# A change to a kernel

A Trainium2 kernel in Tile for eight cores. Each change is traced through the code before it is run; then its result is given, and at the end why.

## The inputs

From the reference program:

~~~python
kernel_name = 'mk_decoder_postln_d1_seqx_r8_d47cce'
~~~

The reference program's inputs, by name, type and shape, before any split over the cores:

~~~text
x: bfloat16 [16, 128, 256]
ctx_512: bfloat16 [16, 128, 64]
L0_xattn_Wq: bfloat16 [256, 256]
L0_xattn_Wkv_expand: bfloat16 [512, 64]
L0_xattn_Wout: bfloat16 [256, 256]
L0_ffn_gate_w: bfloat16 [256, 32]
L0_ffn_w_gate: bfloat16 [32, 256, 96]
L0_ffn_w_up: bfloat16 [32, 256, 96]
L0_ffn_w_down: bfloat16 [32, 96, 256]
~~~

## The kernel

This version passes the check below. Lines that stand in the diff are not repeated here, as marked.

~~~python
import ml_dtypes
import numpy as np
import concourse.bass as bass
from concourse import mybir
from concourse.masks import make_identity
BF = mybir.dt.bfloat16
F32 = mybir.dt.float32
ALU = mybir.AluOpType
ACTF = mybir.ActivationFunctionType
AX = mybir.AxisListType
PSUM = bass.MemoryType.PSUM
EPS = 1e-5
def input_shard_spec():
    return {
        "x": (("core_a", "core_b", "hbm"), None, None),
        "ctx_512": (("core_a", "core_b", "hbm"), None, None),
    }
def _token_of_partition():
    p = np.arange(128)
    return (p // 64) * 64 + 2 * (p % 32) + (p // 32) % 2
def _pack(parts):
    off, cols, n = {}, [], 0
    for k, v in parts.items():
        off[k] = (n, v.shape[1])
        n += v.shape[1]
        cols.append(v)
    return np.concatenate(cols, 1).astype(ml_dtypes.bfloat16), off
def _constants():
    tok = _token_of_partition()
    p = np.arange(128)
    vone = np.repeat(p[:, None] // 32 == np.arange(4)[None, :], 2, 1).astype(float)
    wrong = np.zeros((128, 2, 4, 2))
    for half in range(2):
        wrong[:, :, :, half] = (1e30 * (tok % 2 != half))[:, None, None]
    tri = np.zeros((128, 129))
    tri[:, :128] = tok[:, None] < tok[None, :]
    tri[:, 128] = 1.0
    sel = np.zeros((128, 4, 128))
    for g in range(4):
        sel[p % 32 == g, g] = 1.0
    eb = np.zeros((128, 8, 4, 32))
    for e in range(32):
        eb[e, e // 4, e % 4] = 1.0
    causal = np.where(p[None, :] > tok[:, None], -1e30, 0.0)
    turned = [np.stack([np.roll(v, -32 * d, axis=0) for d in range(4)], 1) for v in (causal, causal.T)]
    first = {
        "vone": vone,
        "wrong": wrong.reshape(128, -1),
        "turned": turned[0].reshape(128, -1),
        "turnedT": turned[1].reshape(128, -1),
    }
    second = {
        "sel": sel.reshape(128, -1),
        "tri": tri,
        "eb": eb.reshape(128, -1),
# ... lines 56 to 63 stand in the diff
    gw, wgate, wup, wdown = (ins["L0_ffn_" + k] for k in ("gate_w", "w_gate", "w_up", "w_down"))
    ENG = mybir.EngineType
    packs, hm_np = _constants()
    cdram = [nc.inline_tensor(p, name=f"cpack{i}") for i, (p, _) in enumerate(packs)]
    hdram = nc.inline_tensor(hm_np, name="hpack")
    pref = np.zeros((8, 2, 16), np.float32)
    for r in range(8):
        for b in range(2):
            pref[r, b, : 2 * r + b] = 1.0
    pdram = nc.inline_tensor(pref.reshape(8, 32), name="ppack")
    with (
        tc.sbuf_pool(name="const", bufs=1) as cp,
        tc.psum_pool(name="ps", bufs=1) as pp,
    ):
        uid = [0]
        def bank(k, shape, dtype=F32):
            uid[0] += 1
            return pp.tile(shape, dtype, name=f"ps{uid[0]}", offset=2048 * k)
        def sb(shape, dtype, name):
            return cp.tile(shape, dtype, name=name)
        xn = [sb([128, 256], BF, f"xn{b}") for b in range(2)]
        xp = [sb([128, 256], BF, f"xp{b}") for b in range(2)]
        xv = [sb([128, 4, 256], BF, f"xv{b}") for b in range(2)]
        cpk = [sb(list(p.shape), BF, f"cpk{i}") for i, (p, _) in enumerate(packs)]
        ctxs = sb([128, 2, 64], BF, "ctxs")
        wkvn = sb([128, 4, 64], BF, "wkvn")
        wqn = sb([128, 2, 256], BF, "wqn")
        won = sb([128, 2, 256], BF, "won")
        gws = sb([128, 2, 32], BF, "gws")
        hm = sb([128, 2], F32, "hm")
        ident_t = sb([128, 128], BF, "ident")
        ident = ident_t[:]
        nc.sync.dma_start(out=xn[0][:], in_=x[0])
# ... lines 97 to 123 stand in the diff
        nc.gpsimd.dma_start(
            out=prf[:].rearrange("e b t -> e (b t)"),
            in_=pdram[bass.ds(pid, 1), :].to_broadcast([32, 32]),
        )
        wgs = sb([128, 2, 3072], BF, "wgs")
        wus = sb([128, 2, 3072], BF, "wus")
        wds = sb([128, 8, 3, 256], BF, "wds")
        for q in range(2):
            e0 = q * 16
            for ws, wd in ((wgs, wgate), (wus, wup)):
                for c in range(2):
                    nc.sync.dma_start(
                        out=ws[:, c, e0 * 96 : e0 * 96 + 1536].rearrange("p (e i) -> p e i", i=96),
                        in_=wd[e0 : e0 + 16].rearrange("e (p c) i -> c p e i", c=2)[c],
                    )
        nc.sync.dma_start(
            out=wds[:].rearrange("p t k h -> p t (k h)"),
            in_=wdown[:, :, :].rearrange("e i h -> (e i h)").rearrange("(t p f) -> p t f", t=8, p=128),
        )
        def C(i, name, p=128):
            o, w = packs[i][1][name]
            return cpk[i][:p, o : o + w]
        turned = [C(0, n).rearrange("p (d k) -> p d k", d=4) for n in ("turned", "turnedT")]
        def add_mask(banks, which, order):
            for g in range(4):
# ... lines 149 to 155 stand in the diff
                        start=True,
                        stop=False,
                        tile_position=(m * 32, g * 32),
# ... lines 159 to 200 stand in the diff
                for d in range(4):
# ... lines 202 to 208 stand in the diff
                            start=True,
                            stop=True,
# ... lines 211 to 245 stand in the diff
                            start=True,
# ... lines 247 to 270 stand in the diff
        negm = [sb([128, 128], BF, f"negm{b}") for b in range(2)]
        for b in range(2):
            nc.gpsimd.memset(negm[b][:], 0.0)
# ... lines 274 to 335 stand in the diff
                        start=ic == 0,
# ... lines 337 to 428 stand in the diff
        mx = sb([128, 2, 8], F32, "mx")
        lm = sb([128, 2, 32], F32, "lm")
# ... lines 431 to 482 stand in the diff
        h3 = [sb([128, 8, 3, 128], BF, f"h3_{b}") for b in range(2)]
        silu_n = [0]
        def experts_up(b):
            h2f = h2[b][:].rearrange("p t k f -> p (t k f)")
            for j in range(6):
                kg, ku = ((0, 1), (2, 3))[silu_n[0] % 2]
                silu_n[0] += 1
                pg = bank(kg, [128, 4, 128])
                pu = bank(ku, [128, 4, 128])
                for w, pt in ((wgs, pg), (wus, pu)):
# ... lines 493 to 507 stand in the diff
            with tc.collective(replica_groups=[list(range(8))], shared_outs=[call[:]], sems=1) as cc:
                (recv,) = cc.sems
                inc = cc.remote_dma_broadcast_einops(
# ... lines 511 to 548 stand in the diff
                    .unsqueeze(2)
                    .to_broadcast([128, 2, 3, 128]),
                    ALU.mult,
# ... lines 552 to 570 stand in the diff
                inc = cc.remote_dma_broadcast_einops(
                    every[:], mine[:], remote_sem=recv, repeat="R p f -> S p R f"
                )
                cc.wait_inc(recv, inc, acquire=[every[:]])
            for s in range(2):
# ... lines 576 to 596 stand in the diff
~~~

## The check

Each version is built for the chip and then run in the instruction-level simulator with its race detector on. The run must end, and the outputs must be finite and agree with the reference within bounds. A version can fail by a data race, a semaphore race, a deadlock, NaN or inf, wrong values, a read of memory that it has not written, or a refusal by the build. The simulator fills memory that was never written with NaN and refuses most reads of bytes that still belong to an earlier tile. Tile gives a tile its slot at its first write; tiles of one tag take their slots in the order in which the code first writes them, while other ready work may be reordered; a deadlock over slots is found when the kernel is built.

## Change 1, to the kernel above

~~~diff
--- before.py
+++ after.py
@@ -56,8 +56,17 @@
     }
     hm = (p[:, None] // 16 % 2 == np.arange(2)[None, :]).astype(np.float32)
     return [_pack(q) for q in (first, second)], hm
+class _InOrder:
+    def __init__(self, tc, engine):
+        self._tc, self._engine = tc, engine
+    def __getattr__(self, name):
+        call = getattr(self._engine, name)
+        def issue(*args, **kwargs):
+            return self._tc.keep_in_program_order(call(*args, **kwargs))
+        return issue
 def kernel(tc, ins, outs):
     nc = tc.nc
+    pe, act, dve = (_InOrder(tc, e) for e in (nc.tensor, nc.scalar, nc.vector))
     out = outs[0]
     x, ctx = ins["x"], ins["ctx_512"]
     wq, wkv, wo = ins["L0_xattn_Wq"], ins["L0_xattn_Wkv_expand"], ins["L0_xattn_Wout"]
@@ -97,27 +106,28 @@
         nc.scalar.preload_act_table_set("natural_log_exp_and_others")
         make_identity(nc, ident)
         nc.gpsimd.dma_start(out=hm[:], in_=hdram[:, :])
+        mhalf = sb([128, 1], F32, "mhalf")
+        nc.gpsimd.memset(mhalf[:], -0.5)
+        epst = sb([128, 1], F32, "epst")
+        nc.gpsimd.memset(epst[:], EPS)
         nc.sync.dma_start(out=xn[1][:], in_=x[1])
         nc.scalar.dma_start(out=ctxs[:], in_=ctx[:, :, :].rearrange("b s c -> s b c"))
         nc.scalar.dma_start(out=wkvn[:], in_=wkv[:, :].rearrange("(a p) c -> p a c", p=128))
-        def load_xv(b):
-            v = x[b].rearrange("(s j par) c -> j s (par c)", s=2, par=2)
+        nc.sync.dma_start(out=wqn[:], in_=wq[:, :].rearrange("(a p) c -> p a c", p=128))
+        nc.scalar.dma_start(out=won[:], in_=wo[:, :].rearrange("(a p) c -> p a c", p=128))
+        nc.sync.dma_start(out=cpk[0][:], in_=cdram[0][:, :])
+        for b in range(2):
             for m in range(4):
                 nc.sync.dma_start(
-                    out=xv[b][m * 32 : m * 32 + 32, :, :].rearrange("j (s p) c -> j s (p c)", s=2), in_=v
-                )
-        def load_xp(b, eng):
+                    out=xv[b][m * 32 : m * 32 + 32, :, :].rearrange("j (s p) c -> j s (p c)", s=2),
+                    in_=x[b].rearrange("(s j par) c -> j s (par c)", s=2, par=2),
+                )
             for s in range(2):
-                v = x[b, s * 64 : s * 64 + 64, :].rearrange("(i par) c -> par i c", par=2)
-                eng.dma_start(out=xp[b][s * 64 : s * 64 + 64, :], in_=v)
-        nc.sync.dma_start(out=cpk[0][:], in_=cdram[0][:, :])
-        load_xv(0)
-        load_xp(0, nc.gpsimd)
-        nc.sync.dma_start(out=wqn[:], in_=wq[:, :].rearrange("(a p) c -> p a c", p=128))
-        load_xv(1)
-        load_xp(1, nc.gpsimd)
+                nc.gpsimd.dma_start(
+                    out=xp[b][s * 64 : s * 64 + 64, :],
+                    in_=x[b, s * 64 : s * 64 + 64, :].rearrange("(i par) c -> par i c", par=2),
+                )
         nc.sync.dma_start(out=cpk[1][:], in_=cdram[1][:, :])
-        nc.sync.dma_start(out=won[:], in_=wo[:, :].rearrange("(a p) c -> p a c", p=128))
         nc.sync.dma_start(out=gws[:], in_=gw[:, :].rearrange("(p c) e -> p c e", c=2))
         pid = nc.gpsimd.partition_id()
         prf = sb([32, 2, 16], F32, "prf")
@@ -149,7 +159,7 @@
                 for r in order:
                     m = (r + g) % 4
                     rows = slice(m * 32, m * 32 + 32)
-                    nc.tensor.matmul(
+                    pe.matmul(
                         banks[r][g * 32 : g * 32 + 32].rearrange("p o h k -> p (o h) k"),
                         ident[rows, rows],
                         turned[which][rows, (g - m) % 4].unsqueeze(1).to_broadcast([32, 4, 128]),
@@ -159,42 +169,41 @@
                     )
         sel = C(1, "sel").rearrange("p (h k) -> p h k", h=4)
         eb = C(1, "eb", 32).rearrange("e (t f) -> e t f", t=8)
-        mhalf = sb([128, 1], F32, "mhalf")
-        nc.gpsimd.memset(mhalf[:], -0.5)
-        epst = sb([128, 1], F32, "epst")
-        nc.gpsimd.memset(epst[:], EPS)
         def layernorm(z, o, tag, on_act):
+            yield
             st = sb([128, 6], F32, "st" + tag)
-            nc.vector.bn_stats(st[:], z)
+            dve.bn_stats(st[:], z)
             ag = sb([128, 2], F32, "ag" + tag)
-            nc.vector.bn_aggr(ag[:], st[:])
+            dve.bn_aggr(ag[:], st[:])
             rs = sb([128, 1], F32, "rs" + tag)
+            yield
             if on_act:
                 ln = sb([128, 1], F32, "ln" + tag)
-                nc.scalar.activation(ln[:], ag[:, 1:2], ACTF.Ln, bias=epst[:])
-                last_exp.append(nc.scalar.activation(rs[:], ln[:], ACTF.Exp, scale=-0.5))
+                act.activation(ln[:], ag[:, 1:2], ACTF.Ln, bias=epst[:])
+                act.activation(rs[:], ln[:], ACTF.Exp, scale=-0.5)
             else:
                 ve = sb([128, 1], F32, "ve" + tag)
-                nc.vector.tensor_scalar(ve[:], ag[:, 1:2], EPS, None, ALU.add)
+                dve.tensor_scalar(ve[:], ag[:, 1:2], EPS, None, ALU.add)
                 nc.gpsimd.tensor_tensor(rs[:], ve[:], mhalf[:], ALU.pow)
-            nc.vector.tensor_scalar(o, z, ag[:, 0:1], rs[:], ALU.subtract, ALU.mult)
+            yield
+            dve.tensor_scalar(o, z, ag[:, 0:1], rs[:], ALU.subtract, ALU.mult)
         x1n = [None, None]
-        last_exp = []
         def tokens(g):
             return slice(g // 2 * 64 + g % 2, g // 2 * 64 + g % 2 + 63, 2)
         def self_attention(b):
             k0 = 4 * b
             pxt = bank(k0, [128, 2, 128], BF)
             for c in range(2):
-                nc.tensor.transpose(pxt[:, c, :], xn[b][:, c * 128 : c * 128 + 128], ident)
+                pe.transpose(pxt[:, c, :], xn[b][:, c * 128 : c * 128 + 128], ident)
             xT = sb([128, 2, 128], BF, f"xT{b}")
             for par in range(2):
-                nc.scalar.activation(
+                act.activation(
                     xT[:].rearrange("p c (i r) -> p c i r", r=2)[:, :, :, par],
                     pxt[:].rearrange("p c (i r) -> p c i r", r=2)[:, :, :, par],
                     ACTF.Copy,
                     scale=hm[:, par : par + 1],
                 )
+            yield
             s1 = bank(k0, [128, 4, 512])
             s1v = s1[:, :, 0:64].rearrange("p m (c j) -> p m c j", c=2)
             for c in range(2):
@@ -202,7 +211,7 @@
                     for g in range(4):
                         m = (g + d) % 4
                         v = xT[m * 32 : m * 32 + 32, c, tokens(g)]
-                        nc.tensor.matmul(
+                        pe.matmul(
                             s1[g * 32 : g * 32 + 32, m, c * 32 : c * 32 + 32],
                             v,
                             v,
@@ -211,35 +220,37 @@
                             tile_position=(m * 32, g * 32),
                         )
             m1 = sb([128, 4, 2], F32, f"m1{b}")
-            nc.vector.tensor_reduce(m1[:], s1v, AX.X, ALU.max)
+            dve.tensor_reduce(m1[:], s1v, AX.X, ALU.max)
+            yield
             s1s = sb([128, 2, 4, 32], F32, f"s1s{b}")
-            nc.vector.tensor_tensor(
+            dve.tensor_tensor(
                 s1s[:].rearrange("p c m j -> p m c j"),
                 s1v,
                 m1[:].unsqueeze(3).to_broadcast([128, 4, 2, 32]),
                 ALU.subtract,
             )
+            yield
             p1t = sb([128, 256], BF, f"p1t{b}")
-            last_exp.append(
-                nc.scalar.activation(p1t[:], s1s[:].rearrange("p c m j -> p (c m j)"), ACTF.Exp, scale=0.25)
-            )
+            act.activation(p1t[:], s1s[:].rearrange("p c m j -> p (c m j)"), ACTF.Exp, scale=0.25)
             ppt = bank(k0, [128, 2, 128], BF)
             for c in range(2):
-                nc.tensor.transpose(ppt[:, c, :], p1t[:, c * 128 : c * 128 + 128], ident)
+                pe.transpose(ppt[:, c, :], p1t[:, c * 128 : c * 128 + 128], ident)
+            yield
             pT = sb([128, 2, 128], BF, f"pT{b}")
-            nc.scalar.copy(pT[:], ppt[:])
+            act.copy(pT[:], ppt[:])
+            yield
             o1 = bank(k0, [128, 4, 512])
             den = o1[:, 1, 256:272].rearrange("p (m c h) -> p m c h", m=4, c=2)
-            nc.tensor.matmul(
+            pe.matmul(
                 den.rearrange("p m c h -> p (m c h)"), ident, C(0, "wrong"), start=True, stop=False
             )
             for c in range(2):
-                nc.tensor.matmul(den[:, :, c, :], pT[:, c, :], C(0, "vone"), start=False, stop=c == 1)
+                pe.matmul(den[:, :, c, :], pT[:, c, :], C(0, "vone"), start=False, stop=c == 1)
             for c in range(2):
                 for d in range(4):
                     for g in range(4):
                         m = (g + d) % 4
-                        nc.tensor.matmul(
+                        pe.matmul(
                             o1[g * 32 : g * 32 + 32, m, c * 32 : c * 32 + 32],
                             pT[m * 32 : m * 32 + 32, c, g * 32 : g * 32 + 32],
                             xv[b][m * 32 : m * 32 + 32, g, c * 128 + m * 32 : c * 128 + m * 32 + 32],
@@ -247,24 +258,26 @@
                             stop=True,
                             tile_position=(m * 32, g * 32),
                         )
+            yield
             r1 = sb([128, 4, 4], F32, f"r1{b}")
-            nc.vector.reciprocal(r1[:], den.rearrange("p m c h -> p m (c h)"))
+            dve.reciprocal(r1[:], den.rearrange("p m c h -> p m (c h)"))
             a1 = sb([128, 4, 4, 16], F32, f"a1{b}")
-            nc.vector.tensor_tensor(
+            dve.tensor_tensor(
                 a1[:],
                 o1[:, :, 0:64].rearrange("p m (q f) -> p m q f", q=4),
                 r1[:].unsqueeze(3).to_broadcast([128, 4, 4, 16]),
                 ALU.mult,
             )
             z1 = sb([128, 256], F32, f"z1{b}")
-            nc.vector.tensor_tensor(
+            dve.tensor_tensor(
                 z1[:].rearrange("p (c m f) -> p c m f", c=2, m=4),
                 a1[:].rearrange("p m (c h) f -> p c m (h f)", c=2),
                 xp[b][:].rearrange("p (c m f) -> p c m f", c=2, m=4),
                 ALU.add,
             )
             x1n[b] = sb([128, 256], BF, f"x1n{b}")
-            layernorm(z1[:], x1n[b][:], f"1{b}", True)
+            yield from layernorm(z1[:], x1n[b][:], f"1{b}", True)
+            yield
         kb = sb([128, 2, 2, 2, 128], BF, "kb")
         vaug = sb([128, 2, 16, 17], BF, "va")
         nc.gpsimd.memset(vaug[:, :, :, 16:17], 1.0)
@@ -274,62 +287,73 @@
         wqT = sb([128, 2, 256], BF, "wqT")
         woT = sb([128, 2, 256], BF, "woT")
         kvT = {}
-        def transposed_weight(wn, wt, k):
+        def weight_transposes(wn, k):
             pt = bank(k, [128, 2, 256], BF)
             for ic in range(2):
                 for oc in range(2):
-                    nc.tensor.transpose(
+                    pe.transpose(
                         pt[:, ic, oc * 128 : oc * 128 + 128], wn[:, oc, ic * 128 : ic * 128 + 128], ident
                     )
-            nc.scalar.copy(wt[:], pt[:])
-        def prep_kv_weights():
+            return pt
+        def prep():
             p0 = bank(4, [64, 2, 128], BF)
             for b in range(2):
-                nc.tensor.transpose(p0[:, b, :], ctxs[:, b, :], ident)
+                pe.transpose(p0[:, b, :], ctxs[:, b, :], ident)
             ctxT = sb([64, 256], BF, "ctxT")
-            nc.scalar.copy(ctxT[:], p0[:].rearrange("p b k -> p (b k)"))
+            act.copy(ctxT[:], p0[:].rearrange("p b k -> p (b k)"))
             p1 = bank(5, [64, 4, 128], BF)
             for a in range(4):
-                nc.tensor.transpose(p1[:, a, :], wkvn[:, a], ident)
+                pe.transpose(p1[:, a, :], wkvn[:, a], ident)
             wkvT = sb([64, 512], BF, "wkvT")
-            nc.scalar.copy(wkvT[:], p1[:].rearrange("p a f -> p (a f)"))
-            kvT["c"], kvT["w"] = ctxT, wkvT
-        def prep_kv():
-            ctxT, wkvT = kvT["c"], kvT["w"]
+            dve.tensor_copy(wkvT[:], p1[:].rearrange("p a f -> p (a f)"))
+            yield
             pk = bank(6, [128, 2, 256])
             for oc in range(2):
-                nc.tensor.matmul(
+                pe.matmul(
                     pk[:, oc, :], wkvT[:, oc * 128 : oc * 128 + 128], ctxT[:], start=True, stop=True
                 )
+            pv = bank(7, [128, 2, 256])
+            for b in range(2):
+                pe.matmul(
+                    pv[:, b, :], ctxT[:, b * 128 : b * 128 + 128], wkvT[:, 256:512], start=True, stop=True
+                )
+            yield
             for half in range(2):
-                nc.scalar.activation(
+                act.activation(
                     kb[:, :, half].rearrange("p o b k -> p o (b k)"),
                     pk[:],
                     ACTF.Copy,
                     scale=hm[:, half : half + 1],
                 )
-            pv = bank(7, [128, 2, 256])
-            for b in range(2):
-                nc.tensor.matmul(
-                    pv[:, b, :], ctxT[:, b * 128 : b * 128 + 128], wkvT[:, 256:512], start=True, stop=True
-                )
-            nc.scalar.copy(
+                yield
+            act.copy(
                 vaug[:, :, :, 0:16].rearrange("p b h c -> p (b h) c"),
                 pv[:].rearrange("p b (h c) -> p (b h) c", h=16),
             )
+            yield
+            ptq = weight_transposes(wqn, 4)
+            dve.tensor_copy(wqT[:], ptq[:])
+            yield
+            pto = weight_transposes(won, 5)
+            act.copy(woT[:], pto[:])
+            yield
         x2n = [None, None]
         x2T = [sb([128, 2, 128], BF, f"x2T{b}") for b in range(2)]
         def cross_attention(b):
             k0 = 4 * b
             px1 = bank(k0, [128, 2, 128], BF)
             for c in range(2):
-                nc.tensor.transpose(px1[:, c, :], x1n[b][:, c * 128 : c * 128 + 128], ident)
+                pe.transpose(px1[:, c, :], x1n[b][:, c * 128 : c * 128 + 128], ident)
             x1T = sb([128, 2, 128], BF, f"x1T{b}")
-            nc.scalar.copy(x1T[:], px1[:])
-            pq = bank(k0 + 1, [128, 2, 128])
+            act.copy(x1T[:], px1[:])
+            order = (1, 2, 3, 0)
+            s2 = {r: bank(k0 + r, [128, 2, 2, 128]) for r in (1, 2, 3)}
+            add_mask(s2, 0, (1, 2, 3))
+            yield
+            pq = bank(k0, [128, 2, 128])
             for oc in range(2):
                 for ic in range(2):
-                    nc.tensor.matmul(
+                    pe.matmul(
                         pq[:, oc, :],
                         wqT[:, ic, oc * 128 : oc * 128 + 128],
                         x1T[:, ic, :],
@@ -337,92 +361,112 @@
                         stop=ic == 1,
                     )
             qT = sb([128, 2, 128], BF, f"qT{b}")
-            nc.scalar.copy(qT[:], pq[:])
-            s2 = [bank(k0 + r, [128, 2, 2, 128]) for r in range(4)]
-            add_mask(s2, 0, (2, 3, 1, 0))
-            for oc in range(2):
-                for r in range(4):
-                    rows = slice(r * 32, r * 32 + 32)
-                    nc.tensor.matmul(
-                        s2[r][:, oc],
-                        qT[rows, oc, :],
-                        kb[rows, oc, :, b, :],
-                        start=False,
-                        stop=oc == 1,
-                        tile_position=(r * 32, 0),
-                    )
-            for r in range(4):
-                nc.vector.tensor_reduce(
+            act.copy(qT[:], pq[:])
+            yield
+            for rs in ((1, 2, 3), (0,)):
+                if rs == (0,):
+                    s2[0] = bank(k0, [128, 2, 2, 128])
+                    add_mask(s2, 0, rs)
+                for oc in range(2):
+                    for r in rs:
+                        rows = slice(r * 32, r * 32 + 32)
+                        pe.matmul(
+                            s2[r][:, oc],
+                            qT[rows, oc, :],
+                            kb[rows, oc, :, b, :],
+                            start=False,
+                            stop=oc == 1,
+                            tile_position=(r * 32, 0),
+                        )
+            yield
+            for r in order:
+                dve.tensor_reduce(
                     negm[b][:, r * 32 : r * 32 + 4].rearrange("p (o h) -> p o h", o=2),
                     s2[r][:],
                     AX.X,
                     ALU.max,
                     negate=True,
                 )
+                yield
+            s3 = {}
+            def masked_scores(rs):
+                for r in rs:
+                    s3[r] = bank(k0 + r, [128, 2, 2, 128])
+                add_mask(s3, 1, rs)
+                for j in range(4):
+                    for r in rs:
+                        rows = slice(r * 32, r * 32 + 32)
+                        pe.matmul(
+                            s3[r][:, j // 2, j % 2, :],
+                            kb[rows, j // 2, j % 2, b, :],
+                            qT[rows, j // 2, :],
+                            start=False,
+                            stop=False,
+                            tile_position=(r * 32, 0),
+                        )
+            def less_max(rs):
+                for j in range(4):
+                    for r in rs:
+                        rows = slice(r * 32, r * 32 + 32)
+                        pe.matmul(
+                            s3[r][:, j // 2, j % 2, :],
+                            sel[rows, j, :],
+                            nmT[rows, :],
+                            start=False,
+                            stop=j == 3,
+                            tile_position=(r * 32, 0),
+                        )
+            masked_scores((1, 2, 3))
+            yield
             pm = bank(k0, [128, 128], BF)
-            nc.tensor.transpose(pm[:], negm[b][:], ident)
+            pe.transpose(pm[:], negm[b][:], ident)
             nmT = sb([128, 128], BF, f"nmT{b}")
-            nc.vector.tensor_copy(nmT[:], pm[:])
-            s3 = [bank(k0 + r, [128, 2, 2, 128]) for r in range(4)]
-            order = (1, 2, 3, 0)
-            add_mask(s3, 1, order)
-            for j in range(4):
-                for r in order:
-                    rows = slice(r * 32, r * 32 + 32)
-                    nc.tensor.matmul(
-                        s3[r][:, j // 2, j % 2, :],
-                        kb[rows, j // 2, j % 2, b, :],
-                        qT[rows, j // 2, :],
-                        start=False,
-                        stop=False,
-                        tile_position=(r * 32, 0),
-                    )
-            for j in range(4):
-                for r in order:
-                    rows = slice(r * 32, r * 32 + 32)
-                    nc.tensor.matmul(
-                        s3[r][:, j // 2, j % 2, :],
-                        sel[rows, j, :],
-                        nmT[rows, :],
-                        start=False,
-                        stop=j == 3,
-                        tile_position=(r * 32, 0),
-                    )
+            dve.tensor_copy(nmT[:], pm[:])
+            yield
+            less_max((1, 2, 3))
+            masked_scores((0,))
+            less_max((0,))
+            yield
             o2 = bank(k0 + 1, [128, 16, 17])
             for r in order:
                 et = sb([128, 4, 128], BF, f"et{b}{r}")
-                last_exp.append(
-                    nc.scalar.activation(et[:], s3[r][:].rearrange("p o h q -> p (o h) q"), ACTF.Exp, scale=0.25)
-                )
+                act.activation(et[:], s3[r][:].rearrange("p o h q -> p (o h) q"), ACTF.Exp, scale=0.25)
                 for j in range(4):
                     head = j // 2 * 8 + 2 * r + j % 2
-                    nc.tensor.matmul(
+                    pe.matmul(
                         o2[:, head, :], et[:, j, :], vaug[:, b, head, :], start=True, stop=True
                     )
+                if r == 2:
+                    yield
+            yield
             r2 = sb([128, 16], F32, f"r2{b}")
-            nc.vector.reciprocal(r2[:], o2[:, :, 16])
+            dve.reciprocal(r2[:], o2[:, :, 16])
             a2 = sb([128, 16, 16], BF, f"a2{b}")
-            nc.vector.tensor_tensor(
+            dve.tensor_tensor(
                 a2[:], o2[:, :, 0:16], r2[:].unsqueeze(2).to_broadcast([128, 16, 16]), ALU.mult
             )
+            yield
             pa = bank(k0 + 2, [128, 2, 128], BF)
             a2f = a2[:].rearrange("p h c -> p (h c)")
             for c in range(2):
-                nc.tensor.transpose(pa[:, c, :], a2f[:, c * 128 : c * 128 + 128], ident)
+                pe.transpose(pa[:, c, :], a2f[:, c * 128 : c * 128 + 128], ident)
             aT = sb([128, 2, 128], BF, f"aT{b}")
-            nc.scalar.copy(aT[:], pa[:])
+            act.copy(aT[:], pa[:])
+            yield
             po = bank(k0 + 3, [128, 256])
             for c in range(2):
-                nc.tensor.matmul(po[:], aT[:, c, :], woT[:, c, :], start=c == 0, stop=c == 1)
+                pe.matmul(po[:], aT[:, c, :], woT[:, c, :], start=c == 0, stop=c == 1)
             z2 = sb([128, 256], F32, f"z2{b}")
-            nc.vector.tensor_tensor(z2[:], po[:], x1n[b][:], ALU.add)
+            dve.tensor_tensor(z2[:], po[:], x1n[b][:], ALU.add)
             x2 = sb([128, 256], BF, f"x2_{b}")
-            layernorm(z2[:], x2[:], f"2{b}", b == 0)
+            yield from layernorm(z2[:], x2[:], f"2{b}", b == 0)
             x2n[b] = x2
+            yield
             px2 = bank(k0 + 2, [128, 2, 128], BF)
             for c in range(2):
-                nc.tensor.transpose(px2[:, c, :], x2[:].rearrange("t (p c) -> t c p", c=2)[:, c, :], ident)
-            nc.scalar.copy(x2T[b][:], px2[:])
+                pe.transpose(px2[:, c, :], x2[:].rearrange("t (p c) -> t c p", c=2)[:, c, :], ident)
+            act.copy(x2T[b][:], px2[:])
+            yield
         cnt = sb([32, 2], F32, "cnt")
         pos = [None, None]
         ms = sb([128, 2, 32], BF, "ms")
@@ -431,52 +475,59 @@
         wt_sb = sb([32, 2, 128], BF, "wtt")
         def router(b):
             k0 = 4 * b
-            pb = bank(k0 + 3, [128, 512])
+            pb = bank(7 if b else 4, [128, 512])
             pl = pb[:, 0:32]
             for c in range(2):
-                nc.tensor.matmul(pl, x2T[b][:, c, :], gws[:, c, :], start=c == 0, stop=c == 1)
+                pe.matmul(pl, x2T[b][:, c, :], gws[:, c, :], start=c == 0, stop=c == 1)
             lg = sb([128, 32], F32, f"lg{b}")
-            nc.vector.tensor_copy(lg[:], pl)
-            nc.vector.max(mx[:, b], lg[:])
+            dve.tensor_copy(lg[:], pl)
+            yield
+            dve.max(mx[:, b], lg[:])
+            yield
             rep = sb([128, 32], F32, f"rep{b}")
-            nc.vector.match_replace(rep[:], mx[:, b], lg[:], -3e38)
-            nc.vector.tensor_tensor(ms[:, b], rep[:], lg[:], ALU.not_equal)
+            dve.match_replace(rep[:], mx[:, b], lg[:], -3e38)
+            yield
+            dve.tensor_tensor(ms[:, b], rep[:], lg[:], ALU.not_equal)
+            yield
             pps = pb[0:32, 256:385]
-            nc.tensor.matmul(pps, ms[:, b], C(1, "tri"), start=True, stop=True)
-            nc.vector.tensor_copy(cnt[:, b : b + 1], pps[:, 128:129])
+            pe.matmul(pps, ms[:, b], C(1, "tri"), start=True, stop=True)
+            dve.tensor_copy(cnt[:, b : b + 1], pps[:, 128:129])
             pos[b] = sb([32, 128], F32, f"pos{b}")
-            nc.scalar.copy(pos[b][:], pps[:, 0:128])
-            nc.vector.tensor_scalar(lm[:, b], lg[:], mx[:, b, 0:1], None, ALU.subtract)
+            act.copy(pos[b][:], pps[:, 0:128])
+            dve.tensor_scalar(lm[:, b], lg[:], mx[:, b, 0:1], None, ALU.subtract)
+            yield
         def router_weights():
             th = sb([128, 2, 32], F32, "th")
-            after_exp(nc.scalar.activation(th[:], lm[:], ACTF.Tanh, scale=0.5))
+            act.activation(th[:], lm[:], ACTF.Tanh, scale=0.5)
+            yield
             dn = sb([128, 2, 32], F32, "dn")
-            nc.vector.tensor_scalar(dn[:], th[:], -1.0, 1.0, ALU.mult, ALU.add)
+            dve.tensor_scalar(dn[:], th[:], -1.0, 1.0, ALU.mult, ALU.add)
             rd = sb([128, 2, 32], F32, "rd")
-            nc.vector.reciprocal(rd[:], dn[:])
+            yield
+            dve.reciprocal(rd[:], dn[:])
+            yield
             ee = sb([128, 2, 32], F32, "ee")
-            nc.vector.scalar_tensor_tensor(ee[:], th[:], 1.0, rd[:], ALU.add, ALU.mult)
+            dve.scalar_tensor_tensor(ee[:], th[:], 1.0, rd[:], ALU.add, ALU.mult)
+            yield
             em = sb([128, 2, 32], F32, "em")
-            nc.vector.tensor_tensor(em[:], ee[:], ms[:], ALU.mult)
+            dve.tensor_tensor(em[:], ee[:], ms[:], ALU.mult)
+            yield
             es = sb([128, 2], F32, "es")
-            nc.vector.tensor_reduce(es[:], em[:], AX.X, ALU.add)
+            dve.tensor_reduce(es[:], em[:], AX.X, ALU.add)
+            yield
             er = sb([128, 2], F32, "er")
-            nc.vector.reciprocal(er[:], es[:])
+            dve.reciprocal(er[:], es[:])
+            yield
             wr = sb([128, 2, 32], BF, "wr")
-            nc.vector.tensor_tensor(
+            dve.tensor_tensor(
                 wr[:], em[:], er[:].unsqueeze(2).to_broadcast([128, 2, 32]), ALU.mult
             )
+            yield
             pw = bank(6, [32, 2, 128], BF)
             for b in range(2):
-                nc.tensor.transpose(pw[:, b, :], wr[:, b, :], ident)
-            nc.scalar.copy(wt_sb[:], pw[:])
-        def after_exp(i):
-            tc.add_manual_dep(
-                i.ins,
-                last_exp[-1].ins.name,
-                mybir.DependencyInfo(mybir.DependencyClass.NoSync, mybir.DependencyReason.DATA),
-                reason="one table switch",
-            )
+                pe.transpose(pw[:, b, :], wr[:, b, :], ident)
+            act.copy(wt_sb[:], pw[:])
+            yield
         def wslice(w, t, k, c):
             return w[:, c, t * 384 + k : t * 384 + k + 382 : 3]
         h2 = [sb([128, 8, 3, 128], BF, f"h2_{b}") for b in range(2)]
@@ -493,15 +544,15 @@
                     for a in range(4):
                         t, k = divmod(4 * j + a, 3)
                         for c in range(2):
-                            nc.tensor.matmul(
+                            pe.matmul(
                                 pt[:, a, :], wslice(w, t, k, c), x2T[b][:, c, :], start=c == 0, stop=c == 1
                             )
                 sg = sb([128, 512], BF, f"sg{b}{j}")
-                i = nc.scalar.activation(sg[:], pg[:].rearrange("p a f -> p (a f)"), ACTF.Silu)
-                after_exp(i)
-                nc.vector.tensor_tensor(
+                act.activation(sg[:], pg[:].rearrange("p a f -> p (a f)"), ACTF.Silu)
+                dve.tensor_tensor(
                     h2f[:, j * 512 : j * 512 + 512], sg[:], pu[:].rearrange("p a f -> p (a f)"), ALU.mult
                 )
+                yield
         wbs = sb([128, 8, 256], BF, "wbs")
         def exchange_counts():
             call = sb([32, 8, 2], F32, "call")
@@ -511,38 +562,42 @@
                     call[:], cnt[:], remote_sem=recv, repeat="R p f -> S p R f"
                 )
                 cc.wait_inc(recv, inc, acquire=[call[:]])
+            yield
             cm = sb([32, 2, 16], F32, "cm")
-            nc.vector.tensor_tensor(
+            dve.tensor_tensor(
                 cm[:],
                 call[:].rearrange("e r b -> e (r b)").unsqueeze(1).to_broadcast([32, 2, 16]),
                 prf[:],
                 ALU.mult,
             )
             base = sb([32, 2], F32, "base")
-            nc.vector.tensor_reduce(base[:], cm[:], AX.X, ALU.add)
+            dve.tensor_reduce(base[:], cm[:], AX.X, ALU.add)
             thr = sb([32, 2], F32, "thr")
-            nc.vector.tensor_scalar(thr[:], base[:], -1.0, 1024.0, ALU.mult, ALU.add)
+            dve.tensor_scalar(thr[:], base[:], -1.0, 1024.0, ALU.mult, ALU.add)
             wtf = sb([32, 2, 128], BF, "wtf")
             for b in range(2):
-                nc.vector.scalar_tensor_tensor(
+                dve.scalar_tensor_tensor(
                     wtf[:, b, :], pos[b][:, 0:128], thr[:, b : b + 1], wt_sb[:, b, :], ALU.is_lt, ALU.mult
                 )
+            yield
             for tt in range(4):
                 pwb = bank(4 + tt % 2, [128, 2, 256])
                 for a in range(2):
-                    nc.tensor.matmul(
+                    pe.matmul(
                         pwb[:, a, :],
                         eb[:, 2 * tt + a, :],
                         wtf[:].rearrange("e b s -> e (b s)"),
                         start=True,
                         stop=True,
                     )
-                nc.scalar.copy(wbs[:, 2 * tt : 2 * tt + 2, :], pwb[:])
+                act.copy(wbs[:, 2 * tt : 2 * tt + 2, :], pwb[:])
+                yield
         ov = out[:, :, :].rearrange("(r b) (s i par) c -> b s par i r c", b=2, s=2, par=2)
+        pys = [None, None]
         def experts_down(b):
-            py = bank(6 + b, [128, 256])
+            py = pys[b] = bank(6 + b, [128, 256])
             for tt in range(4):
-                nc.vector.tensor_tensor(
+                dve.tensor_tensor(
                     h3[b][:, 2 * tt : 2 * tt + 2],
                     h2[b][:, 2 * tt : 2 * tt + 2],
                     wbs[:, 2 * tt : 2 * tt + 2, b * 128 : b * 128 + 128]
@@ -552,19 +607,20 @@
                 )
                 for t in (2 * tt, 2 * tt + 1):
                     for k in range(3):
-                        nc.tensor.matmul(
+                        pe.matmul(
                             py[:],
                             h3[b][:, t, k, :],
                             wds[:, t, k, :],
                             start=t == 0 and k == 0,
                             stop=t == 7 and k == 2,
                         )
-            return py
-        def finish(b, py):
+                yield
+        def finish(b):
+            py = pys[b]
             mine = sb([128, 256], BF, f"mine{b}")
             z3 = sb([128, 256], F32, f"z3{b}")
-            nc.vector.tensor_tensor(z3[:], py[:], x2n[b][:], ALU.add)
-            layernorm(z3[:], mine[:], f"3{b}", False)
+            dve.tensor_tensor(z3[:], py[:], x2n[b][:], ALU.add)
+            yield from layernorm(z3[:], mine[:], f"3{b}", False)
             every = sb([128, 8, 256], BF, f"every{b}")
             with tc.collective(replica_groups=[list(range(8))], shared_outs=[every[:]], sems=1) as cc:
                 (recv,) = cc.sems
@@ -576,21 +632,25 @@
                 for par in range(2):
                     g = 2 * s + par
                     nc.sync.dma_start(out=ov[b, s, par], in_=every[g * 32 : g * 32 + 32])
-        self_attention(0)
-        prep_kv_weights()
-        prep_kv()
-        transposed_weight(wqn, wqT, 6)
-        self_attention(1)
-        transposed_weight(won, woT, 7)
-        cross_attention(0)
-        cross_attention(1)
-        router(0)
-        router(1)
-        router_weights()
-        experts_up(0)
-        exchange_counts()
-        experts_up(1)
-        py0 = experts_down(0)
-        py1 = experts_down(1)
-        finish(0, py0)
-        finish(1, py1)
+        work = {
+            "p": prep(),
+            "W": router_weights(),
+            "X": exchange_counts(),
+        }
+        for b in range(2):
+            work[f"s{b}"] = self_attention(b)
+            work[f"c{b}"] = cross_attention(b)
+            work[f"r{b}"] = router(b)
+            work[f"u{b}"] = experts_up(b)
+            work[f"d{b}"] = experts_down(b)
+            work[f"f{b}"] = finish(b)
+        def do(order):
+            for name in order.split():
+                next(work[name], None)
+        do("s0 p s1 s0 s0 p p s0 p p s0 s0 p p s0 s0 s1 s0 s0 s1 s1 c0 s1 c0 s1 s1 c0 c0 c0 c0 c0 c0 c0 s1 s1 s1")
+        do("c0 c1 c0 c1 c1 c1 c1 c0 c1 c0 c1 c0 c1 c0 c1 c0 c1 c0 c0 c1 c0 c1")
+        do("u0 c1 c1 r0 u0 c1 r0 c1 r0 c1 u0 r0 c1 c1 r0 u0 r1 r1 u0 r1 r1 u0 r1 X W u1 W W u1 W W W u1 W W u1")
+        do("W X u1 X u1 X d0 X d0 X d0 d0 d1 f0 f0 d1 f0 d1 f0 d1 f1 f1 f1 f1")
+        for name, g in work.items():
+            assert next(g, None) is None
+            assert g.gi_frame is None, name
~~~

### Trace

1. Inventory, in diff order.
- `_InOrder` wraps `nc.tensor`, `nc.scalar`, `nc.vector` as `pe`, `act`, `dve`; each result goes through `tc.keep_in_program_order`.
- `mhalf`, `epst` memsets move up; the loads of `wqn`, `won`, `cpk[0]`, `xv`, `xp` are reordered, and `won` moves to the scalar queue.
- `layernorm`, `self_attention`, `prep`, `cross_attention`, `router`, `router_weights`, `experts_up`, `exchange_counts`, `experts_down`, `finish` become generators.
- `prep` uses banks 4 to 7; `cross_attention` splits r=0 from (1,2,3), with `pq` now in bank k0; the router bank for b=0 becomes 4 (was 3).
- `after_exp` and `last_exp` go; `do(...)` strings interleave the generators.

2. Do the step counts match the strings? Work segments per generator: `self_attention` 10, since `layernorm` contributes three yields; `prep` 7; `cross_attention` 19; `router` 5; `router_weights` 9; `experts_up` 6; `exchange_counts` 6; `experts_down` 4; `finish` 4. Counted in the strings: s0 10, s1 10, p 7; c0 is 9 in the first string and 10 in the second, 19; c1 is 12 and 7, 19; r0 5, r1 5; u0 6, u1 4+2; W 8+1; X 1+5; d0 4, d1 4; f0 4, f1 4. Generators ending in a yield finish on the closing `next`, so `gi_frame` is None. Both assertions hold.

3. Does any read come before its writer in emitted order?
- c0#1 reads `x1n[0]`: s0#10 stands earlier in "s0 s0 s1 s1 c0". c1#1 follows s1#10.
- c0#2 reads `wqT`, and c0#3 reads `kb`; all seven p precede.
- r0#1 and u0#1 read `x2T[0]`, written in c0#19 at the end of the second string. r1#1 and u1 follow c1#19.
- W#1 reads both halves of `lm`, and X#1 sends both columns of `cnt`; r1#5 precedes "X W".
- X#2 reads `wt_sb`; the last string opens "W X", and that W is #9.
- d0#1 needs `wbs` for tt=0, from X#3; X#4, X#5 and X#6 stay ahead of d0#2 and d0#3. d0#4 follows X#6.
- f0#1 reads `pys[0]` after d0#4; f1#1 follows d1#4.
Each order is right.

4. Bank lifetimes while two generators interleave. A later tile on a bank whose earlier tile is still to be read could be a cycle under fixed program order.
- prep against s1: s1#1 puts `pxt` in bank 4 after p#1, where `ctxT` has already been copied from `p0`; `pxt` is read out inside s1#1. p#6 then puts `ptq` in 4 and copies it at once. `pk` (6) is read in p#3 and p#4, `pv` (7) in p#5, `pto` (5) in p#7. s1#2 takes 4 to 7 after p#7. No tile is still owed a read.

5. The router moved to bank 4 while c1 runs. Is bank 4 still in use by c1? The order is c1#13, #14, r0#1, c1#15, r0#2, c1#16, r0#3, c1#17, r0#4, c1#18, c1#19, r0#5. The last bank 4 tile of c1 is `s3[0]`, read by `act.activation(et[:], s3[r][:]...)` for r=0 in c1#12. From #13 on, c1 touches bank 5 (`o2`), 6 (`pa`, `px2`) and 7 (`po`). So `pb` lives alone in bank 4. r1 takes bank 7 after `po` was read in c1#15. `pw` and later `py` of b=0 follow one another in 6; `py` of b=1 takes 7 after r1#5. `pwb` takes 4 and 5 after r0. u0 and u1 alternate 0,1 and 2,3 after c0#19, and read each pair in its own segment.

6. Inside `cross_attention`, bank k0 carries `px1`, `pq`, `s2[0]`, `pm`, `s3[0]`. Their readers are `x1T` (segment 1), `qT` (2), the last reduce (7), `nmT` (9), `et` for r=0 (12). Each successor's first write is emitted after the former reader. `s3[1..3]` is written in segment 8, after the reduces of segments 4 to 7. `o2` shares bank k0+1 with `s3[1]`: r=1 comes first in `order`, so the activation that reads `s3[1]` precedes the first `o2` matmul. `less_max` closes over `nmT`, assigned in segment 9 and called in 10.

7. Accumulation bits. The mask matmuls use start=True per quadrant and cover all 512 columns; scores then use start=False. The Trainium skill's PSUM page says a start clears the bank times the quadrants written, and that matmuls complete in order. For r=0 alone, the mask writes quadrants g=0..3 from row tiles m=g, then a score from row tile 0 covers all four quadrants of the same bank. Is that a new collision? The skill page warns of two row tiles in one bank and quadrant at once. The old code's `(2, 3, 1, 0)` mask order ended on r=0, g=3, m=3, directly followed by the r=0 score from row tile 0, so that overlap already went through this check. The four masks themselves are in disjoint quadrants, which the page measures as clean. Some doubt stays, since their spacing is now tighter.

8. Other accumulation groups. In `o1`, the `den` group finishes before the start=True products reach bank 1, now by fixed order. In `pb`, `pl` is copied to `lg` before `pps` starts. `py` for b=0 and b=1 are in separate banks, so the interleaving d1 with f0 clears nothing shared.

9. Removed ordering. `after_exp` was a NoSync edge for table switches only. c1 uses `on_act` False in its second layernorm, and its Exps end in c1#12, before u0's first Silu at c1#13's side. A wrong set would otherwise be prevented by the load that the skill says is placed before each activation needing one.

10. Can fixed engine order deadlock with the collectives? Every consumer is emitted after its producer, and each bank's next tile after the last use of the previous one, so program order is itself a valid schedule. X#1 and each `finish` send before they wait, alike on all eight cores. The body of `wait_inc` is not shown; the f1 pow on GpSimd depends only on earlier work.

11. Operand rules and loads. `dve.tensor_copy` of `p1` and `ptq` reads bf16 PSUM into SBUF, which VectorE may do. The GpSimd `pow` touches only SBUF `ve`, `rs`, `mhalf`. `epst` is written before use. The moved DMAs keep shapes and slices; scalar is a legal plain DMA issuer. SBUF growth is nil.

12. Weighing. The riskiest new access is the router's bank 4 under c1, closed by the `et` read of `s3[0]` in c1#12. The residual risks are the builder's `keep_in_program_order` and the single-bank masks for r=0. No printed line leads to a fault, so the version is expected to pass.

Verdict before the run: it passes the check (chance of passing: 85 in 100).

### Result

The version passed the check.

## Why change 1 passed

A near version deadlocked:

~~~text
concourse.bass_interp.DeadlockException: Deadlock detected!
Tile ps47_734 (needed by I-743, InstMatmult from kernel.py::65) is waiting for a slot of tag 'offset=6144 bytes=2048 bufs=1 align_bytes=32' of pool 'ps' (bufs=1); all of that tag's slots are held by ps45_728.
If the tiles on a line above must be live at the same time, raise bufs= for their tag or give some of them another tag.
If tiles on the same bytes must be live at the same time, give one of them other bytes, for example with offset= or a larger ring window.
Core 0, ins I-744, InstMatmult from kernel.py::65 deadlocked waiting for instruction I-743, InstMatmult from kernel.py::65 to start in instruction I-744
[cut]
~~~

From that version to this one:

~~~diff
--- before.py
+++ after.py
@@ -476,5 +476,5 @@
         def router(b):
             k0 = 4 * b
-            pb = bank(k0 + 3, [128, 512])
+            pb = bank(7 if b else 4, [128, 512])
             pl = pb[:, 0:32]
             for c in range(2):
~~~

The interleaving could most easily have broken at the router's bank while `experts_up(0)` runs. `pb` stays live from r0#1, which writes `pl`, to r0#5, which writes `pps` and copies it to `cnt` and `pos`. Between them the third string issues u0#2 and u0#3. u0#2 takes `((0, 1), (2, 3))[1]`, so its `pu` is in bank 3.

The line `pb = bank(7 if b else 4, [128, 512])` puts the b=0 tile in bank 4. c1's last reader of that bank, the `et` Exp of `s3[0]`, is in c1#12, before r0#1.

In the near version `bank(k0 + 3, [128, 512])` gave bank 3 for b=0. Its message names offset=6144, which is 2048 * 3, held by ps45 and wanted by ps47. Counting the `bank` calls in the order of the `do` strings makes the 45th `pb` of r0#1 and the 47th the `pu` of u0#2: r0#1 is followed directly by u0#2, which makes `pg` and then `pu`. `pu` waits for `pb` to be released. That release needs the `pps` matmul, which `keep_in_program_order` holds behind `pu`'s matmuls on the tensor engine.

The deciding rule comes from the code and the message: with an engine's order fixed, its first write to a bank's next tile must be issued after its own last use of the previous one. The earlier kernel also used `k0 + 3`, but it called `router(0)` whole before `experts_up(0)`.

The trace in hindsight. The forecast was right. Step 5 decided it: `pb` is alone in bank 4 and u0 keeps to banks 0 to 3; step 4 had stated the cycle rule. The step did not say that bank 3 would have collided with u0#2.

Step 3 is false in "X#4, X#5 and X#6 stay ahead of d0#2 and d0#3": the last string gives X#4, d0#1, X#5, d0#2, X#6, d0#3, so X#6 follows d0#2. Nothing breaks, since d0#2 needs only X#4 and d0#4 needs X#6.

Step 7 is false in "which the page measures as clean": the PSUM page's clean runs on different quadrants of one bank are of two different engines, and for two TensorE writes it quotes that different row tiles cannot access one bank at the same time.

The doubts about `keep_in_program_order` and the r=0 masks are settled for the build and simulator only; the chip was not run. Step 10 left `wait_inc` open: by default it holds no engine.

To carry over. When generators are interleaved under a fixed engine order, list for each PSUM bank every tile issued between another tile's first write and last use. A tile that spans several yields needs a bank that no interleaved generator takes between the tile's first write and its last use on the same fixed-order engine, here the tensor engine.
